# A change to a kernel

A Trainium2 kernel in Tile. Each change is traced through the code before it is run; then its result is given, and at the end why.

## The inputs

From the reference program:

~~~python
kernel_name = 'mk_xattn_ffn_d2_seqx_r4_1a9d7b'
~~~

The reference program's inputs, by name, type and shape:

~~~text
x: float32 [4, 512, 512]
ctx_1024: float32 [4, 512, 256]
L0_xattn_in_proj_w: float32 [512, 256]
L0_xattn_conv_w: float32 [512, 4]
L0_xattn_conv_b: float32 [512]
L0_xattn_x_proj_w: float32 [48, 512]
L0_xattn_dt_proj_w: float32 [512, 16]
L0_xattn_dt_proj_b: float32 [512]
L0_xattn_A_log: float32 [512, 16]
L0_xattn_D: float32 [512]
L0_ffn_gate_weight: float32 [64, 512]
L0_ffn_gate_up_proj: float32 [64, 384, 512]
L0_ffn_down_proj: float32 [64, 512, 192]
L0_ffn_similarity: float32 [64, 64]
L1_xattn_Wq: float32 [512, 2048]
L1_xattn_Wk: float32 [256, 2048]
L1_xattn_Wv: float32 [256, 2048]
L1_xattn_Wo: float32 [2048, 512]
L1_xattn_gq: float32 [128]
L1_xattn_gk: float32 [128]
L1_ffn_w1: float32 [2048, 512]
L1_ffn_w2: float32 [512, 2048]
~~~

## The kernel

This version passes the check below. Parts that the changes do not touch are left out, as marked.

~~~python
from contextlib import ExitStack
import concourse.bass as bass
import concourse.tile as tile
from concourse import mybir
from concourse._compat import with_exitstack
from concourse.masks import make_identity
F32 = mybir.dt.float32
F16 = mybir.dt.float16
BF16 = mybir.dt.bfloat16
I16 = mybir.dt.int16
I32 = mybir.dt.int32
U32 = mybir.dt.uint32
AF = mybir.ActivationFunctionType
ALU = mybir.AluOpType
AX = mybir.AxisListType
PSUM = bass.MemoryType.PSUM
DRAM = bass.MemoryType.DRAM
P = 128
B, S, DM = 4, 512, 512
NT = B * S // P
NC = DM // P
CTX = 256
EPS = 1e-5
DS, DC, DR = 16, 4, 16
NG = 4
E, TOPK, SEL, FI = 64, 8, 4, 192
THRESH = 0.5
FL = FI - P
FIRST, THREE = ((96, 4), (64, 16), (32, 42)), 42
ROOM = [2 * P + next((m for m, end in FIRST if i < end), 0) for i in range(E)]
BASE = [2 * i + min(i, THREE) for i in range(E + 1)]
ROWS = [sum(ROOM[:i]) for i in range(E + 1)]
NB = BASE[E]
# ... lines 34 to 52 stand in the diff
    t = pool.tile(shape, F32, name=f"rs_t_{tag}", tag=f"rs_t_{tag}")
    nc.scalar.activation(t, v, AF.Sqrt)
# ... lines 55 to 59 left out
def layernorm_stats(nc, pool, xs, tag):
# ... lines 61 to 63 left out
        st = pool.tile([P, 6], F32, name=f"st_{tag}", tag=f"st_{tag}")
        nc.vector.bn_stats(st, x)
        nc.vector.bn_aggr(mv[:, i, :], st)
    ve = pool.tile([P, n], F32, name=f"ve_{tag}", tag=f"ve_{tag}")
    nc.vector.tensor_scalar(ve, mv[:, :, 1], EPS, None, ALU.add)
    rstd = pool.tile([P, n], F32, name=f"rstd_{tag}", tag=f"rstd_{tag}")
    rsqrt(nc, pool, rstd, ve, tag)
# ... lines 71 to 81 stand in the diff
    def __init__(self, cm, x_all, w, dr, const, work, row, psum):
        self.cm, self.x_all, self.dr = cm, x_all, dr
        self.work, self.row, self.psum = work, row, psum
        nc = self.nc = cm.nc
        self.gwT = const.tile([P, NC, E], F32, name="gwT")
# ... lines 87 to 94 stand in the diff
        sts = self.work.tile([P, 6], F32, name="g_st")
        nc.vector.bn_stats(sts, self.x_all[:, t, :])
        mv = self.work.tile([P, 2], F32, name="g_mv")
        nc.vector.bn_aggr(mv, sts)
# ... lines 99 to 105 stand in the diff
        mv, rstd = self.s[t]
        xn = self.s[t] = self.row("xn")
        nc.vector.tensor_scalar(xn, self.x_all[:, t, :], mv[:, 0:1], rstd, ALU.subtract, ALU.mult)
        nc.sync.dma_start(self.dr["xn"][t * P:(t + 1) * P, :], xn)
    def turn(self, t):
        xn = self.s[t]
        pt = self.s[t] = self.psum([P, NC, P], "g_pt", t)
# ... lines 113 to 125 left out
        nc.vector.tensor_reduce(nmx, pl, AX.X, ALU.max, negate=True)
# ... lines 127 to 132 left out
        top = self.work.tile([P, TOPK], F32, name="g_top")
# ... lines 134 to 142 left out
def ssm_phase(ctx, cm, x_all, w, kv, dr):
    tc, nc = cm.tc, cm.nc
    pool = {n: ctx.enter_context(tc.tile_pool(name=f"a_p{n}", bufs=n)) for n in (1, 2, 3, 4, 5, 6)}
    cp = ctx.enter_context(tc.tile_pool(name="a_const", bufs=1))
    small = ctx.enter_context(tc.tile_pool(name="a_small", bufs=2))
    dp = ctx.enter_context(tc.tile_pool(name="a_dram", bufs=1, space=DRAM))
    ps = ctx.enter_context(tc.tile_pool(name="a_ps", bufs=1, space=PSUM))
    py = ctx.enter_context(tc.tile_pool(name="a_py", bufs=1, space=PSUM))
    pda = ctx.enter_context(tc.tile_pool(name="a_pda", bufs=2, space=PSUM))
    KC = CTX // P
    NP = DS // 2
# ... lines 154 to 160 left out
    for n, shape in (("conv_w", [P, NC, DC]), ("conv_b", [P, NC]), ("D", [P, NC])):
# ... lines 162 to 167 left out
    for at, rows_ in ((slice(0, DR), slice(0, DR)), (slice(R // 2, R), slice(DR, DR + 2 * DS))):
        nc.scalar.dma_start(xpT[:, :, at],
                            w["x_proj_wT"][:, rows_].rearrange("(c p) k -> p c k", p=P))
    dtT = cp.tile([DR + 1, DM], F32, name="dtT")
    nc.scalar.dma_start(dtT[0:DR, :], w["dt_proj_wT"])
    nc.scalar.dma_start(dtT[DR:, :], w["dt_proj_b"])
    nc.scalar.activation(negA, negA, AF.Exp)
# ... lines 175 to 180 stand in the diff
    def load_ctx(b, again=False):
        t = pool[2].tile([P, KC, S + DC - 1], F32, name="ctxb")
        nc.vector.memset(t[:, :, 0:DC - 1], 0.0)
        nc.sync.dma_start(t[:, :, DC - 1:],
# ... lines 185 to 188 left out
        st[b] = dict(ctx=t, w=[], u=[], gz=[], delta=[], du=[], bb=[], cb=[],
                     mv=small.tile([P, NC, 2], F32, name="mv"))
    def load_wcv(b, c):
        t = pool[2].tile([P, KC, DC, P], F32, name="wcvc")
# ... lines 193 to 197 left out
            s["pin"] = ps.tile([P, S], F32, name="pin")
        for i in parts:
            k, j = divmod(i, DC)
            nc.tensor.matmul(s["pin"], s["w"][c][:, k, j, :], s["ctx"][:, k, j:j + S], start=i == 0,
                             stop=i == KC * DC - 1)
# ... lines 203 to 208 left out
        pin = (ps if c % 2 else py).tile([P, S], F32, name="pin0", tag="pa" if c % 2 else "yT")
        for k in range(KC):
            nc.tensor.matmul(pin, winT[:, k, c * P:(c + 1) * P], s["ctx"][:, k, DC - 1:],
                             start=k == 0, stop=k == KC - 1)
# ... lines 213 to 240 left out
        ve = small.tile([P, NC], F32, name="ve_a")
        nc.gpsimd.tensor_scalar(ve, s["mv"][:, :, 1], EPS, None, ALU.add)
        s["rstd"] = small.tile([P, NC], F32, name="rstd_a")
        nc.gpsimd.tensor_tensor(s["rstd"], ve, half, ALU.pow)
# ... lines 245 to 262 left out
    def rows(b, g):
        for name, row in (("bb", g * NG), ("cb", DS + g * NG)):
            t = pool[4].tile([P, NG, S], F32, name=name, tag=name)
            nc.sync.dma_start(
                t, bc_dram[b, row:row + NG, :].unsqueeze(0).to_broadcast([P, NG, S]))
            st[b][name].append(t)
# ... lines 269 to 273 left out
        e, wt = (pool[1].tile([P, S], F32, name=n) for n in ("e", "wt"))
        s["e"], s["wt"] = e, wt
        nc.scalar.activation(e, pdt, AF.Abs)
        nc.scalar.activation(e, e, AF.Exp, scale=-1.0)
        nc.scalar.activation(wt, e, AF.Identity, bias=cm.ones[:, 0:1])
# ... lines 279 to 285 left out
        e, wt, ln = s["e"], s["wt"], s["ln"]
# ... lines 287 to 299 left out
        cols = slice(g * HG * HD, (g + 1) * HG * HD)
        wvs[n // (S // P)] = t = pool[2].tile([P, KC, HG * HD], F32, name="Wv")
        nc.sync.dma_start(t, w["Wv"][:, cols].rearrange("(k p) e -> p k e", p=P))
    def values(b, n, Wv):
        g, kc = divmod(n, S // P)
        pv = pvs[b, n] = ps.tile([P, HG * HD], F32, name="pv")
        at = slice(DC - 1 + kc * P, DC - 1 + (kc + 1) * P)
        for k in range(KC):
            nc.tensor.matmul(pv, st[b]["ctx"][:, k, at], Wv[:, k, :], start=k == 0,
# ... lines 309 to 315 stand in the diff
    dBus, dAs, hcs, yTs = {}, {}, {}, {}
    def inputs(q):
# ... lines 318 to 363 left out
        pg = ps.tile([P, NC, P], F32, name="pgz", tag="pa")
# ... lines 365 to 376 left out
    def ahead(b, s):
# ... lines 378 to 400 left out
        if s == 20 and b + 1 < B:
            start(b + 1)
        if s == 20 and b + 1 == B:
# ... lines 404 to 423 stand in the diff
        load_wcv(b, 1)
    load_ctx(0)
# ... lines 426 to 444 left out
    start(1)
    load_wv(0)
# ... lines 447 to 454 stand in the diff
        if i == 3:
            direct(b, c)
# ... lines 457 to 464 left out
        late = 6 if c == NC - 1 or q < NP else 1
        if i == late + 1:
            take_gate(b, c)
        if b + 1 < B:
# ... lines 469 to 488 stand in the diff
def bmid(ap, n):
    return ap.unsqueeze(1).to_broadcast([ap.shape[0], n, ap.shape[1]])
@with_exitstack
def moe_phase(ctx, cm, x_all, w, kv, dr, out):
    tc, nc = cm.tc, cm.nc
    keep = ctx.enter_context(tc.tile_pool(name="b_keep", bufs=1))
    dp = ctx.enter_context(tc.tile_pool(name="b_dram", bufs=1, space=DRAM))
    y_dram = dp.tile([ROWS[E], DM], F32, name="y_dram")
    z_dram = dp.tile([NOV * P, DM], F32, name="z_dram")
    r = dict(wk=keep.tile([P, NT, TOPK], F32, name="wk"),
             pos=keep.tile([P, NT, TOPK], I32, name="pos"),
             tok=keep.tile([P, 3, E], I32, name="tok"),
             widx=keep.tile([P, E], I32, name="widx"),
             nov=keep.tile([E, 1], F32, name="nov"),
             room=keep.tile([E, 1], F32, name="room"),
             many=keep.tile([1, 1], I32, name="many"))
# ... lines 505 to 513 stand in the diff
    with tc.manual_schedule():
        attend(cm, x_all, w, kv, y_dram, r["wk"], r["pos"], tern, out)
@with_exitstack
def combine(ctx, cm, x_all, y_dram, wk, pos):
    gp = ctx.enter_context(cm.tc.tile_pool(name="b_comb", bufs=8))
    for t in range(NT):
        for k in range(TOPK):
            combine_slot(cm, gp, x_all, y_dram, wk, pos, t, k)
def combine_slot(cm, pool, x_all, y_dram, wk, pos, t, k):
    nc = cm.nc
    yg = gather(nc, pool, "yg", DM, y_dram[:, :], pos[:, t, k:k + 1])
# ... lines 525 to 531 stand in the diff
    ps = ctx.enter_context(tc.tile_pool(name="r_ps", bufs=1, space=PSUM))
    pt2 = ctx.enter_context(tc.tile_pool(name="r_pt", bufs=2, space=PSUM))
    vec, gp, act, pe = nc.vector, nc.gpsimd, nc.scalar, nc.tensor
    plan = Plan()
    LOW, SL = 11, TOPK
    HALF = NT // 2
# ... lines 538 to 584 stand in the diff
        z = router.top(t)
        vec.tensor_scalar(m48[:, t], z[:, 1:, 0:E], 0.0, None, ALU.is_lt)
    def count(t):
# ... lines 588 to 624 left out
        lane = c["lane"][0:E, :]
# ... lines 626 to 650 left out
    codes = r["codes"] = more.tile([P, NT, E], F32, name="codes")
    top = r["top"] = more.tile([P, NT, TOPK], F32, name="slot_codes")
    def code(h):
        at = slice(h * HALF, (h + 1) * HALF)
# ... lines 655 to 658 left out
    col = cp.tile([P, NT, TOPK], I16, name="slot_col")
    lin = cp.tile([P, NT, TOPK], I16, name="slot_lin")
    def decode(h):
        at = slice(h * HALF, (h + 1) * HALF)
        v = p2.tile([P, HALF, TOPK], I32, name="v")
        vec.tensor_scalar(v, top[:, at, :], -1.0, None, ALU.add)
        for out, op, by in ((col, ALU.arith_shift_right, 7), (lin, ALU.bitwise_and, P - 1)):
# ... lines 666 to 670 left out
        vec.tensor_tensor(ol, bmid(lin[:, t, :], P), c["lin"], ALU.is_equal)
        ob = p2.tile([P, 3 * E, SL], F16, name="ob")
        vec.tensor_tensor(ob, bmid(col[:, t, :], 3 * E), c["col"].rearrange("p a e k -> p (a e) k"),
                          ALU.is_equal)
        ot = p2.tile([P, P, SL], F16, name="ot")
        act.activation(ot, ol, AF.Copy, scale=c["tok"][:, t:t + 1])
# ... lines 677 to 679 left out
            c["list"] = pt2.tile([P, 3 * E], F32, name="plist", tag="pt")
# ... lines 681 to 691 left out
        cnt = r["count"] = more.tile([E, 1], F32, name="count")
        vec.tensor_reduce(cnt, d, AX.X, ALU.add)
        key = cp.tile([E, 1], F32, name="key")
        vec.tensor_scalar(key, cnt, float(E), c["lane"][0:E, :], ALU.mult, ALU.subtract)
        ks = cp.tile([E, E], F32, name="keys")
# ... lines 697 to 700 left out
        c["at"] = cp.tile([E, E], F16, name="at")
        vec.tensor_scalar(c["at"], c["e"][0:E, :], place, None, ALU.is_equal)
# ... lines 703 to 705 left out
        rows = cp.tile([P, E], F32, name="rows")
        vec.tensor_scalar(rows, pp, float(P), c["lane"], ALU.mult, ALU.add)
        vec.tensor_copy(r["widx"], rows)
    def to_places():
# ... lines 710 to 712 left out
        for a in range(3):
            pe.transpose(pl[:, a, :], ls[:, a, :], c["ident"])
        lT = cp.tile([E, 3, P], F16, name="lT")
        act.copy(lT, pl)
        pk = ps.tile([P, 3, E], F32, name="ptok", tag="big1")
# ... lines 718 to 738 stand in the diff
                plan.at(PACE * t + d, mask, t)
            else:
                plan.at(PACE * t + d, getattr(router, name), t)
        plan.at(PACE * t + 8.4, count, t)
        if t % HALF == HALF - 1:
            plan.at(PACE * t + 8.6, take_mask, t // HALF)
    T = PACE * (NT - 1) + 8.4
    plan.at(T + 0.7, mapping)
# ... lines 747 to 808 stand in the diff
        if self.sq is None:
            return
        i, sq = self.sq
        pss = self.psum([P, self.KB], "kpss")
        for j in range(self.KB):
            self.nc.tensor.matmul(pss[:, j:j + 1], sq[:, j * P:(j + 1) * P], self.cm.ones[:, 0:1],
                                  start=True, stop=True)
        self.sq, self.pss = None, (i, pss)
    def take(self):
        if self.pss is None:
            return
# ... lines 820 to 826 stand in the diff
    t = pool.tile([P, width], F32, name=name)
    nc.gpsimd.indirect_dma_start(out=t[0:n, :], out_offset=None, in_=table,
                                 in_offset=bass.IndirectOffsetOnAxis(ap=index, axis=0))
    return t
class Expert:
    def __init__(self, cm, wp, sp, ps, pg, po, w, xn_dram):
        self.cm, self.nc = cm, cm.nc
# ... lines 834 to 848 stand in the diff
        for j, n in enumerate(s["n"]):
            pt = self.ps.tile([P, NC, P], F32, name="pt")
            for c in range(NC):
                nc.tensor.transpose(pt[:, c, 0:n], s["xg"][j][0:n, c * P:(c + 1) * P],
                                    self.cm.ident[0:n, 0:n])
            out = s["xT"][:, :, j * P:j * P + n]
            (nc.vector.tensor_copy if j == 1 else nc.scalar.copy)(out, pt[:, :, 0:n])
    def gate_up(self, s):
        nc, n = self.nc, sum(s["n"])
        pgs = []
        for m in range(3):
            pg = self.pg.tile([P, 3 * P], F32, name="pg")
            for c in range(NC):
                nc.tensor.matmul(pg[:, 0:n], s["wg"][:, c, m * P:(m + 1) * P], s["xT"][:, c, 0:n],
                                 start=c == 0, stop=c == NC - 1)
            pgs.append(pg)
        sg = self.sp.tile([P, 2, 3 * P], F32, name="sg")
        h = s["h"] = self.sp.tile([P, 2, 3 * P], F32, name="h")
        nc.scalar.activation(sg[:, 0, 0:n], pgs[0][:, 0:n], AF.Silu)
        nc.scalar.activation(sg[FL:, 1, 0:n], pgs[1][0:FL, 0:n], AF.Silu)
        nc.vector.tensor_tensor(h[FL:, 1, 0:n], sg[FL:, 1, 0:n], pgs[1][FL:, 0:n], ALU.mult)
        nc.vector.tensor_tensor(h[:, 0, 0:n], sg[:, 0, 0:n], pgs[2][:, 0:n], ALU.mult)
        n = s["n"][0]
        nc.scalar.copy(h[0:FL, 1, 0:n], h[FL:, 1, 0:n])
    def down(self, s, outs):
        nc = self.nc
        pos = []
        for j, n in enumerate(s["n"]):
            po = self.po.tile([P, DM], F32, name="po")
            nc.tensor.matmul(po[0:n, :], s["h"][:, 0, j * P:j * P + n], s["wd"][:, 0, :],
                             start=True, stop=False)
            pos.append(po)
        for j, n in enumerate(s["n"]):
            half = slice(0, FL) if j == 0 else slice(FL, P)
            nc.tensor.matmul(pos[j][0:n, :], s["h"][half, 1, j * P:j * P + n],
                             s["wd"][half, 1, :], start=False, stop=True)
        for j, (n, po, out) in enumerate(zip(s["n"], pos, outs)):
# ... lines 886 to 923 stand in the diff
    c = {}
    codes, chosen = r["codes"], r["chosen"]
    wt = r["weights"] = pool.tile([P, NT, E], F32, name="wt")
    tmp = pool.tile([P, NT, E], F32, name="slot_tmp")
    LOW = 11
    top = pool.tile([P, NT, TOPK], F32, name="slot_top")
# ... lines 930 to 933 left out
        for (m, end), less in zip(FIRST[1:], [m for m, _ in FIRST[2:]] + [0]):
# ... lines 935 to 940 left out
        vec.tensor_tensor(nov, r["count"], room, ALU.subtract)
# ... lines 942 to 944 left out
        first = c["first"] = pool.tile([E, 1], F32, name="s_first")
        vec.tensor_scalar(first, place, float(2 * P), None, ALU.mult)
        for (m, end), less in zip(FIRST, [m for m, _ in FIRST[1:]] + [0]):
# ... lines 948 to 950 left out
        gp.iota(i, pattern=[[0, 1]], base=0, channel_multiplier=1 << LOW)
        e = c["lane"] = pool.tile([E, 1], F32, name="s_e")
# ... lines 953 to 959 left out
        vec.tensor_copy(r["many"], pp)
# ... lines 961 to 967 left out
    def load():
        nc.sync.dma_start(wt, dr["z"][:, :, 0, 0:E].rearrange("t p e -> p t e"))
# ... lines 970 to 979 left out
        at = slice(q * NC, (q + 1) * NC)
        pt = ps.tile([E, NC, P], F32, name="pwT", tag="pt")
# ... lines 982 to 989 left out
    def inside(n):
# ... lines 991 to 994 left out
        elif n == 2:
            vec.tensor_tensor(codes, codes, bmid(c["first"], NT), ALU.add)
        elif n == 3:
            vec.tensor_tensor(codes, codes, tmp, ALU.mult)
# ... lines 999 to 1032 stand in the diff
    vec, gp = nc.vector, nc.gpsimd
    cp = ctx.enter_context(tc.tile_pool(name="o_const", bufs=1))
    p2 = ctx.enter_context(tc.tile_pool(name="o_p2", bufs=2))
    shape = [P, NT, TOPK]
    def iota(shape, name, pattern, mult=0, dtype=F32):
        t = cp.tile(shape, I32, name=f"o_{name}_i")
        gp.iota(t, pattern=pattern, base=0, channel_multiplier=mult)
        f = cp.tile(shape, dtype, name=f"o_{name}")
        vec.tensor_copy(f, t)
        return f
# ... lines 1043 to 1046 left out
    tokf = iota([P, NT], "tok", [[P, NT]], mult=1)
    lane = iota([P, 1], "lane", [[0, 1]], mult=1)
    tok = cp.tile([P, NOV], I32, name="o_tok")
    widx = cp.tile([P, NOV], I32, name="o_widx")
    with tc.tile_pool(name="o_ps", bufs=1, space=PSUM) as ps:
        ends = []
# ... lines 1053 to 1075 left out
        vec.tensor_scalar(v, r["top"], -1.0, None, ALU.add)
# ... lines 1077 to 1079 left out
        ef, inner, over, wo, row = (cp.tile(shape, F32, name=f"o_{n}")
                                    for n in ("ef", "inner", "over", "wo", "row"))
# ... lines 1082 to 1094 left out
        vec.tensor_scalar(inner, r["top"], 0.5, None, ALU.is_ge)
# ... lines 1096 to 1107 left out
        for name, op, by in (("blk", ALU.arith_shift_right, 7), ("lin", ALU.bitwise_and, P - 1)):
# ... lines 1109 to 1124 left out
        done = cp.tile([E, NOV], F32, name="o_done")
# ... lines 1126 to 1149 left out
class Ternary:
    def __init__(self, cm, keep, w):
        self.cm, self.w = cm, w
        self.out = [keep.tile([P, NC * DH], BF16, name=f"w{n}") for n in (1, 2)]
        self.mean = [keep.tile([P, 1], F32, name=f"wmean{n}") for n in (1, 2)]
        self.identb = keep.tile([P, P], BF16, name="identb")
        self.part = [keep.tile([P, NC], F32, name=f"part{n}") for n in (1, 2)]
        self.ws = [keep.tile([P, 1], F32, name=f"ws{n}") for n in (1, 2)]
    def tasks(self, pool, ps):
        cm, nc = self.cm, self.cm.nc
        def load(n, c):
            t = pool.tile([P, DH], F32, name="wf")
            src = self.w[f"w{n + 1}T"].rearrange("(c p) o -> c p o", p=P)
            if n == 0:
                nc.sync.dma_start(t, src[c])
            else:
# ... lines 1166 to 1173 stand in the diff
            nc.vector.tensor_reduce(one, self.part[n], AX.X, ALU.add)
            pm = ps.tile([P, 1], F32, name="pm", tag="pt")
            nc.tensor.matmul(pm, cm.ones, one, start=True, stop=True)
# ... lines 1177 to 1188 stand in the diff
        return [lambda f=f, a=a: f(*a) for f, *a in calls]
def quantize(nc, out, t, scale):
    nc.vector.tensor_scalar(t, t, scale, MAGIC, ALU.mult, ALU.add)
    nc.gpsimd.tensor_scalar(out, t, -MAGIC, 1.0, ALU.add, ALU.mult)
@with_exitstack
def attend(ctx, cm, x_all, w, kv, y_dram, wk, pos, tern, out):
# ... lines 1195 to 1197 left out
    pmm = ctx.enter_context(tc.tile_pool(name="c_pmm", bufs=3, space=PSUM))
    psc = ctx.enter_context(tc.tile_pool(name="c_psc", bufs=2, space=PSUM))
    ptr = ctx.enter_context(tc.tile_pool(name="c_ptr", bufs=2, space=PSUM))
# ... lines 1201 to 1212 left out
    def fetch(n):
        for _ in range(n):
            t, k = rows.pop(0)
            ygs.append((gather(nc, pool[4], "yg", DM, y_dram[:, :], pos[:, t, k:k + 1]), t, k))
# ... lines 1217 to 1236 left out
    def turn_x(t):
        xn = st.pop(("c", t))
        pt = ptr.tile([P, NC, P], F32, name="pt")
        for c in range(NC):
            nc.tensor.transpose(pt[:, c, :], xn[:, c * P:(c + 1) * P], cm.ident)
        xnTs[t] = pool[4].tile([P, NC, P], F32, name="xnT")
        nc.scalar.copy(xnTs[t], pt)
# ... lines 1244 to 1313 left out
    def weights(n, i):
        e, tot = es[n, i]
        nc.vector.reciprocal(tot, tot)
        nc.vector.tensor_scalar(e, e, tot, None, ALU.mult)
# ... lines 1318 to 1476 left out
    def later(time, f, *a):
        steps.append((time, len(steps), f, a))
    GAP, FLIGHT = 1.25, 3.5
# ... lines 1480 to 1482 left out
    for i in range(NC):
# ... lines 1484 to 1493 left out
        if i < KB - 1:
            later(end + 18, weights, 0, i)
        if i < KB - 2:
# ... lines 1497 to 1502 stand in the diff
    load_o(0, 0)
    load_kv(3)
    for u in range(KB, len(heads) * KB + 2):
# ... lines 1506 to 1622 left out
~~~

## The check

Each version is built for the chip and then run in the instruction-level simulator with its race detector on. The run must end, and the outputs must be finite and agree with the reference within bounds. A version can fail by a data race, a semaphore race, a deadlock, NaN or inf, wrong values, a read of memory that it has not written, or a refusal by the build. The simulator fills memory that was never written with NaN and refuses most reads of bytes that still belong to an earlier tile. Tile gives a tile its slot at its first write; tiles of one tag take their slots in the order in which the code first writes them, while other ready work may be reordered; a deadlock over slots is found when the kernel is built.

## Change 1, to the kernel above

~~~diff
--- before.py
+++ after.py
@@ -34,19 +34,28 @@
 NOV = (B * S * TOPK - (P + 1)) // P
 H, HD = 16, 128
 HG = 4
-KEYS_EARLY = [(b, h) for g in range(H // HG) for b in (B - 1, 0)
-              for h in range(g * HG, (g + 1) * HG) if b or h < 8]
+KEYS_LATE = [(b, h) for b in (2, 3) for h in range(8, H)]
 DH = 2048
 RESET = 1e30
 MAGIC = 12582912.0
 class Common:
     def __init__(self, tc, pool):
         nc = tc.nc
-        self.tc, self.nc = tc, nc
+        self.tc, self.nc, self.pool = tc, nc, pool
         self.ident = pool.tile([P, P], F32, name="ident")
         make_identity(nc, self.ident)
         self.ones = pool.tile([P, P], F32, name="ones")
         nc.vector.memset(self.ones, 1.0)
+        self.half = pool.tile([P, 1], F32, name="mhalf")
+        nc.vector.memset(self.half, -0.5)
+    def gains(self, w):
+        nc, pool = self.nc, self.pool
+        g = pool.tile([HD, 2], F32, name="gains")
+        nc.scalar.dma_start(g[:, 0:1], w["gq"])
+        nc.scalar.dma_start(g[:, 1:2], w["gk"])
+        self.gkq = pool.tile([HD, 1], F32, name="gkq")
+        nc.gpsimd.tensor_tensor(self.gkq, g[:, 0:1], g[:, 1:2], ALU.mult)
+        nc.gpsimd.tensor_scalar(self.gkq, self.gkq, HD ** -0.5, None, ALU.mult)
 def rsqrt(nc, pool, out, v, tag):
     shape = list(out.shape)
     r = pool.tile(shape, F32, name=f"rs_r_{tag}", tag=f"rs_r_{tag}")
@@ -71,11 +80,15 @@
     return mv, rstd
 class Plan:
     def __init__(self):
-        self.steps = []
+        self.steps, self.count, self.now = [], 0, 0
     def at(self, time, f, *a):
-        self.steps.append((time, len(self.steps), f, a))
+        self.steps.append((time, self.count, f, a))
+        self.count += 1
     def run(self):
-        for *_, f, a in sorted(self.steps, key=lambda x: x[:2]):
+        while self.steps:
+            step = min(self.steps, key=lambda x: x[:2])
+            self.steps.remove(step)
+            self.now, _, f, a = step
             f(*a)
 class Gate:
     W = E + SEL
@@ -87,8 +100,6 @@
         nc.sync.dma_start(self.gwT, w["gate_wT"].rearrange("(c p) e -> p c e", p=P))
         self.four = const.tile([P, TOPK], F32, name="four")
         nc.vector.memset(self.four, 2.0)
-        self.half = const.tile([P, 1], F32, name="ghalf")
-        nc.vector.memset(self.half, -0.5)
         self.s = {}
     def stats(self, t):
         nc = self.nc
@@ -99,7 +110,7 @@
         ve = self.work.tile([P, 1], F32, name="g_ve")
         nc.gpsimd.tensor_scalar(ve, mv[:, 1:2], EPS, None, ALU.add)
         rstd = self.work.tile([P, 1], F32, name="g_rstd")
-        nc.gpsimd.tensor_tensor(rstd, ve, self.half, ALU.pow)
+        nc.gpsimd.tensor_tensor(rstd, ve, self.cm.half, ALU.pow)
         self.s[t] = mv, rstd
     def norm(self, t):
         nc = self.nc
@@ -175,6 +186,7 @@
     nc.vector.tensor_scalar(negA, negA, -1.0, -1e-27, ALU.mult, ALU.min)
     half = cp.tile([P, NC], F32, name="half")
     nc.vector.memset(half, -0.5)
+    cm.gains(w)
     bc_dram = dp.tile([B, R // 2, S], F32, name="bc_dram")
     wcv_dram = dp.tile([P, KC, DC, DM], F32, name="wcv_dram")
     st = {}
@@ -309,7 +321,7 @@
                              stop=k == KC - 1)
     def take_values(b, n):
         g, kc = divmod(n, S // P)
-        v = pool[2].tile([P, HG * HD], F32, name="v")
+        v = pool[1].tile([P, HG * HD], F32, name="v")
         nc.scalar.copy(v, pvs.pop((b, n)))
         nc.sync.dma_start(kv["v"][b, g, :, kc, :], v)
     seq = [(b, c, i) for b in range(B) for c in range(NC) for i in range(NP)]
@@ -404,20 +416,39 @@
             load_ctx(0, again=True)
         if s in (26, 28, 30, 31):
             rows(b, (26, 28, 30, 31).index(s))
-    keys = Keys(cm, w, kv, cp, small, lambda n: pool[1].tile([P, S], F32, name=f"k_{n}",
-                                                             tag={"sq": "e", "kT": "wt"}[n]),
-                lambda shape, name: ps.tile(shape, F32, name=name,
-                                            tag={"pk": "pin", "kpss": "pa"}[name]),
-                lambda b: (st[b]["ctx"], DC - 1), lambda: pool[2].tile([P, KC, HG * HD], F32,
-                                                                       name="k_w", tag="wcvc"))
-    jobs = list(KEYS_EARLY)
-    chunks = list(dict.fromkeys(h // HG for _, h in jobs))
-    def some_keys(s):
-        if s not in (1, 5, 9, 13, 17, 21, 24, 30):
-            b, h = jobs.pop(0)
-            keys.task(b, h)
-            if jobs and jobs[0][1] // HG != h // HG and chunks:
-                keys.load(chunks.pop(0))
+    def key_bank(shape, name):
+        last = keys.batch == 0 and name == "pk"
+        return ps.tile(shape, F32, name=name, tag="pin" if last else "pa")
+    keys = Keys(cm, w, kv, small, lambda n: pool[1].tile([P, S], F32, name=f"k_{n}",
+                                                         tag={"sq": "e", "kT": "wt"}[n]),
+                key_bank, lambda b: (st[b]["ctx"], DC - 1))
+    def key_steps(b, s, ends):
+        if 1 <= b < B - 1:
+            for j, at in enumerate((3, 6, 11, 14)):
+                if not ends and s == at - 3:
+                    keys.load(j, j + 1, pool[2], "k_w")
+                if not ends and s == at + 3:
+                    keys.take()
+                if ends and s == at:
+                    keys.task(b + 1, j)
+                if ends and s == at + 1:
+                    keys.evict()
+                if ends and s == at + 2:
+                    keys.squares()
+        if b == B - 2 and ends and s in (18, 22):
+            h = s - 18
+            keys.load(h, h + HG, pool[2], "wcvc")
+        if b == B - 1:
+            h = s // 2
+            if not ends and s % 2:
+                keys.take()
+            if ends and s % 2:
+                keys.evict()
+            if ends and s % 2 == 0:
+                keys.squares()
+                keys.task(0, h)
+                if h in (HG, 2 * HG):
+                    keys.load(h + HG, h + 2 * HG, pool[2], "wcvc")
     def start(b):
         load_ctx(b)
         load_wcv(b, 0)
@@ -447,8 +478,8 @@
     SL = NC * NP
     for q, (b, c, i) in enumerate(seq):
         inputs(q + 2)
-        keys.evict()
         decays(q + 1)
+        key_steps(b, q % SL, False)
         if i == 2 and q > 2:
             result(*seq[q - 3][:2])
         scan(q)
@@ -469,20 +500,17 @@
             ahead(b + 1, q % SL)
         if i == late:
             gate(b, c)
-        if b == B - 2 and q % SL in (18, 22):
-            keys.load(chunks.pop(0))
         if q % 8 == 2 and q + 8 < len(seq):
             load_wv(q // 2 + 4)
-        if q % SL % 2 == 0:
+        if q % 2:
             values((b + 1) % B, q % SL // 2, wvs[q // 8])
-        else:
-            take_values((b + 1) % B, q % SL // 2)
+        elif q > 0:
+            take_values(*last)
+        last = (b + 1) % B, q % SL // 2
         sums(q - 1)
-        if b == B - 1:
-            some_keys(q % SL)
+        key_steps(b, q % SL, True)
     sums(len(seq) - 1)
-    assert not jobs
-    keys.evict()
+    take_values(*last)
     keys.squares()
     keys.take()
     result(B - 1, NC - 1)
@@ -505,9 +533,12 @@
     tern = Ternary(cm, keep, w)
     with ExitStack() as es:
         more = es.enter_context(tc.tile_pool(name="b_more", bufs=1))
-        with tc.manual_schedule():
-            route(cm, x_all, w, kv, dr, r, more)
-        experts(cm, w, kv, dr, y_dram, r, tern, more)
+        keys = Keys(cm, w, kv, es.enter_context(tc.tile_pool(name="b_small", bufs=2)), None, None,
+                    None)
+        with tc.manual_schedule(), tc.tile_pool(name="e_w", bufs=4) as wp:
+            ex = Experts(cm, w, dr, y_dram, r, wp)
+            route(cm, x_all, w, kv, dr, r, more, keys, ex)
+            ex.run(tern, more, keys, kv)
         many = nc.values_load(r["many"][0:1, 0:1], min_val=0, max_val=NOV)
         with tc.If(many > 0):
             rest(cm, x_all, w, dr["xn"], z_dram, r, many)
@@ -525,7 +556,7 @@
     nc.vector.scalar_tensor_tensor(x_all[:, t, :], yg, wk[:, t, k:k + 1], x_all[:, t, :],
                                    ALU.mult, ALU.add)
 @with_exitstack
-def route(ctx, cm, x_all, w, kv, dr, r, more):
+def route(ctx, cm, x_all, w, kv, dr, r, more, keys, ex):
     tc, nc = cm.tc, cm.nc
     cp = ctx.enter_context(tc.tile_pool(name="r_const", bufs=1))
     p2 = ctx.enter_context(tc.tile_pool(name="r_p2", bufs=2))
@@ -538,47 +569,47 @@
     c = {}
     def small_psum(shape, dtype=F32):
         return ps.tile(shape, dtype, name="psmall")
-    def consts():
-        def iota(shape, name, pattern, base=0, mult=0, dtype=I32, pool=cp):
-            t = pool.tile(shape, dtype, name=name)
-            gp.iota(t, pattern=pattern, base=base, channel_multiplier=mult)
-            return t
-        def cast(t, name, dtype=F32):
-            f = cp.tile(list(t.shape), dtype, name=name)
-            act.copy(f, t)
-            return f
-        c["e"] = cast(iota([P, E], "ie_i", [[1, E]]), "ie")
-        c["lane"] = cast(iota([P, 1], "lane_i", [[0, 1]], mult=1), "lane")
-        c["tok"] = cast(iota([P, NT], "tok_i", [[P, NT]], mult=1), "tokf")
-        c["col"] = iota([P, 3, E, SL], "col", [[1, 3], [16, E], [0, SL]], dtype=I16)
-        c["lin"] = iota([P, P, SL], "lin", [[1, P], [0, SL]], dtype=I16)
-        c["bias"] = cast(iota([1, HALF, E], "bias_i", [[0, HALF], [1 << LOW, E]]), "bias", BF16)
+    def iota(shape, name, pattern, mult=0, dtype=I32):
+        t = cp.tile(shape, dtype, name=name)
+        gp.iota(t, pattern=pattern, base=0, channel_multiplier=mult)
+        return t
+    def cast(t, name, dtype=F32):
+        f = c[name] = cp.tile(list(t.shape), dtype, name=name)
+        act.copy(f, t)
+    def ones():
         c["ones"] = cp.tile([P, P], F16, name="ones16")
-        vec.memset(c["ones"], 1.0)
+        gp.memset(c["ones"], 1.0)
         c["onesb"] = cp.tile([1, P], BF16, name="onesb")
-        vec.memset(c["onesb"], 1.0)
-        c["ident"] = cast(cm.ident, "ident16", F16)
-        before = cp.tile([P, P], F32, name="before")
-        gp.affine_select(out=before, in_=cm.ones, pattern=[[1, P]], compare_op=ALU.is_gt, fill=0.0,
-                         base=0, channel_multiplier=-1)
-        c["before"] = cast(before, "before16", F16)
+        gp.memset(c["onesb"], 1.0)
+        cast(cm.ident, "ident", F16)
+    def likes():
         gp.affine_select(out=sim, in_=sim, pattern=[[1, E]], compare_op=ALU.not_equal, fill=1.0,
                          base=0, channel_multiplier=-1)
+    def made(name, shape, pattern, mult=0, dtype=F32):
+        t = iota(shape, f"{name}_i", pattern, mult)
+        plan.at(plan.now + 5, cast, t, name, dtype)
+    def before():
+        t = cp.tile([P, P], F32, name="before_i")
+        gp.affine_select(out=t, in_=cm.ones, pattern=[[1, P]], compare_op=ALU.is_gt, fill=0.0,
+                         base=0, channel_multiplier=-1)
+        plan.at(plan.now + 5, cast, t, "before", F16)
+    def lanes():
         c["lanes"] = cp.tile([E, P], F16, name="lanes")
         act.copy(c["lanes"], c["lane"][0:E, :].to_broadcast([E, P]))
+    def rows_16():
+        c["col"] = iota([P, 3, E, SL], "col", [[1, 3], [16, E], [0, SL]], dtype=I16)
+    def lanes_16():
+        c["lin"] = iota([P, P, SL], "lin", [[1, P], [0, SL]], dtype=I16)
+    for time, f, *a in ((3, ones), (8, likes), (10, made, "e", [P, E], [[1, E]]),
+                        (11, made, "lane", [P, 1], [[0, 1]], 1),
+                        (12, made, "tok", [P, NT], [[P, NT]], 1), (14, before),
+                        (15, made, "bias", [1, HALF, E], [[0, HALF], [1 << LOW, E]], 0, BF16),
+                        (20, lanes), (25, rows_16), (33, lanes_16)):
+        plan.at(time, f, *a)
     sim = cp.tile([E, E], F32, name="sim")
     nc.sync.dma_start(sim, w["similarity"])
     router = Gate(cm, x_all, w, dr, cp, p2, lambda n: p2.tile([P, DM], F32, name=f"g_{n}"),
                   lambda shape, name, t: pt2.tile(shape, F32, name=name, tag="pt"))
-    ctxT = cp.tile([P, CTX // P, B * S], F32, name="k_ctx")
-    nc.sync.dma_start(ctxT, w["ctxT"].rearrange("(k p) s -> p k s", p=P))
-    turns = [0]
-    def key_psum(shape, name):
-        turns[0] += name == "pk"
-        return ps.tile(shape, F32, name=name, tag=f"pk{turns[0] % 2}" if name == "pk" else name)
-    keys = Keys(cm, w, kv, cp, p2, lambda n: p2.tile([P, S], F32, name=f"k_{n}"), key_psum,
-                lambda b: (ctxT, b * S),
-                lambda: p2.tile([P, CTX // P, HG * HD], F32, name="k_w"))
     m48 = r["m48"] = more.tile([P, NT, 2, E], F16, name="m48")
     mT = cp.tile([E, NT, P], F16, name="mT")
     def mask(t):
@@ -718,21 +749,7 @@
         for a in range(3):
             pe.matmul(pk[:, a, :], lT[:, a, :], c["at"], start=True, stop=True)
         vec.tensor_copy(r["tok"], pk)
-    PACE = 3
-    jobs = [(b, h) for g in range(H // HG) for b in range(B) for h in range(g * HG, (g + 1) * HG)
-            if (b, h) not in KEYS_EARLY]
-    left = [sum(h // HG == g for _, h in jobs) for g in range(H // HG)]
-    keys.load(0)
-    keys.load(1)
-    def some_keys():
-        b, h = jobs.pop(0)
-        keys.evict()
-        keys.task(b, h)
-        g = h // HG
-        left[g] -= 1
-        if left[g] == 0 and g + 2 < H // HG:
-            keys.load(g + 2)
-    plan.at(0.1, consts)
+    PACE = 2.7
     for t in range(NT):
         for name, d in zip(Gate.STEPS, (0, 2, 2.7, 3.8, 5.5, 7.2)):
             if name == "top":
@@ -747,62 +764,48 @@
     for h in range(2):
         plan.at(T + 4 + h * 0.7, remap, h)
         plan.at(T + 6 + h * 1.5, ranks, h)
-        plan.at(T + 7.5 + h * 4, code, h)
-        plan.at(T + 11 + h * 4, decode, h)
-    plan.at(T + 8, totals)
-    plan.at(T + 10.5, places)
-    plan.at(T + 12, weight_rows)
-    U = T + 17
+        plan.at(T + 7.5 + h * 2.5, code, h)
+        plan.at(T + 9 + h * 2.5, decode, h)
+    U = T + 10.5
+    plan.at(U + 1, totals)
+    plan.at(U + 5, places)
+    plan.at(U + 6, weight_rows)
+    plan.at(U + 7, ex.load_weights, 0)
+    plan.at(U + 7, ex.load_weights, 1)
     for t in range(NT):
-        plan.at(U + 1.7 * t, onehots, t)
-        plan.at(U + 1.7 * t + 3, tokens, t)
-    V = U + 1.7 * NT + 4
-    plan.at(V, to_places)
-    times = [PACE * t + 3.3 for t in range(1, NT, 2)]
-    times += [T + 0.8 + 3.5 * i for i in range(int((V - T) / 3.5))]
-    times += [V + 1 + i for i in range(len(jobs) - len(times))]
-    for time in times:
-        plan.at(time, some_keys)
+        plan.at(U + 2.6 * t, onehots, t)
+        plan.at(U + 2.6 * t + 3, tokens, t)
+    plan.at(U + 2.6 * NT + 4, to_places)
     plan.run()
-    keys.evict()
-    keys.squares()
-    keys.take()
 class Keys:
     KC = CTX // P
     KB = S // P
-    def __init__(self, cm, w, kv, const, small, row, psum, ctx, weights):
-        nc = cm.nc
-        self.cm, self.nc, self.w, self.kv = cm, nc, w, kv
-        self.small, self.row, self.psum, self.ctx, self.weights = small, row, psum, ctx, weights
-        gains = const.tile([HD, 2], F32, name="gains")
-        nc.sync.dma_start(gains[:, 0:1], w["gq"])
-        nc.sync.dma_start(gains[:, 1:2], w["gk"])
-        self.gkq = const.tile([HD, 1], F32, name="gkq")
-        nc.gpsimd.tensor_tensor(self.gkq, gains[:, 0:1], gains[:, 1:2], ALU.mult)
-        nc.gpsimd.tensor_scalar(self.gkq, self.gkq, HD ** -0.5, None, ALU.mult)
+    def __init__(self, cm, w, kv, small, row, psum, ctx, direct=False):
+        self.cm, self.nc, self.w, self.kv = cm, cm.nc, w, kv
+        self.small, self.row, self.psum, self.ctx, self.direct = small, row, psum, ctx, direct
         self.wk = {}
         self.pk = self.sq = self.pss = None
-    def load(self, g):
-        t = self.wk[g] = self.weights()
-        self.nc.sync.dma_start(t, self.w["Wk"][:, g * HG * HD:(g + 1) * HG * HD].rearrange(
-            "(k p) e -> p k e", p=P))
+    def load(self, h0, h1, pool, tag):
+        t = pool.tile([P, self.KC, (h1 - h0) * HD], F32, name="k_w", tag=tag)
+        self.nc.sync.dma_start(t, self.w["Wk"][:, h0 * HD:h1 * HD].rearrange("(k p) e -> p k e",
+                                                                             p=P))
+        for h in range(h0, h1):
+            self.wk[h] = t[:, :, (h - h0) * HD:(h - h0 + 1) * HD]
     def task(self, b, h):
-        self.squares()
         ctx, at = self.ctx(b)
+        self.batch = b
         pk = self.psum([HD, S], "pk")
-        cols = slice(h % HG * HD, (h % HG + 1) * HD)
         for k in range(self.KC):
-            self.nc.tensor.matmul(pk, self.wk[h // HG][:, k, cols], ctx[:, k, at:at + S],
-                                  start=k == 0, stop=k == self.KC - 1)
+            self.nc.tensor.matmul(pk, self.wk[h][:, k, :], ctx[:, k, at:at + S], start=k == 0,
+                                  stop=k == self.KC - 1)
         self.pk = b, h, pk
     def evict(self):
-        self.take()
         if self.pk is None:
             return
         b, h, pk = self.pk
         sq, kT = self.row("sq"), self.row("kT")
         self.nc.scalar.activation(sq, pk, AF.Square)
-        self.nc.scalar.activation(kT, pk, AF.Copy, scale=self.gkq)
+        self.nc.scalar.activation(kT, pk, AF.Copy, scale=self.cm.gkq)
         self.nc.sync.dma_start(self.kv["k"][b, h], kT)
         self.pk, self.sq = None, (b * H + h, sq)
     def squares(self):
@@ -820,7 +823,13 @@
         i, pss = self.pss
         ms = self.small.tile([P, self.KB], F32, name="k_ms")
         self.nc.scalar.activation(ms, pss, AF.Copy, bias=EPS, scale=1.0 / HD)
-        self.nc.sync.dma_start(self.kv["ms"][:, i * self.KB:(i + 1) * self.KB], ms)
+        rows = slice(i * self.KB, (i + 1) * self.KB)
+        if self.direct:
+            rk = self.small.tile([P, self.KB], F32, name="k_rk")
+            self.nc.gpsimd.tensor_tensor(rk, ms, self.cm.half.to_broadcast([P, self.KB]), ALU.pow)
+            self.nc.sync.dma_start(self.kv["r"][rows, :].rearrange("n p -> p n"), rk)
+        else:
+            self.nc.sync.dma_start(self.kv["ms"][:, rows], ms)
         self.pss = None
 def gather(nc, pool, name, width, table, index):
     n = index.shape[0]
@@ -834,15 +843,20 @@
         self.wp, self.sp, self.ps, self.pg, self.po = wp, sp, ps, pg, po
         self.w, self.xn_dram = w, xn_dram
     def load(self, widx, toks):
-        nc, s = self.nc, {}
+        s = {}
+        self.load_rows(s, toks)
+        self.load_weights(s, widx)
+        return s
+    def load_rows(self, s, toks):
         s["n"] = [t.shape[0] for t in toks]
-        s["xg"] = [gather(nc, self.wp, f"xg{min(j, 1)}", DM, self.xn_dram[:, :], t)
+        s["xg"] = [gather(self.nc, self.wp, f"xg{min(j, 1)}", DM, self.xn_dram[:, :], t)
                    for j, t in enumerate(toks)]
+    def load_weights(self, s, widx):
+        nc = self.nc
         s["wg"] = gather(nc, self.wp, "wg", NC * 2 * FI, self.w["gate_up"], widx).rearrange(
             "p (c f) -> p c f", c=NC)
         s["wd"] = gather(nc, self.wp, "wd", 2 * DM, self.w["down"], widx).rearrange(
             "p (j h) -> p j h", j=2)
-        return s
     def turn_x(self, s):
         nc = self.nc
         s["xT"] = self.sp.tile([P, NC, 3 * P], F32, name="xT")
@@ -886,38 +900,82 @@
             yo = self.sp.tile([P, DM], F32, name="yo")
             (nc.scalar.copy if j == 1 else nc.vector.tensor_copy)(yo[0:n, :], po[0:n, :])
             nc.sync.dma_start(out, yo[0:n, :])
-@with_exitstack
-def experts(ctx, cm, w, kv, dr, y_dram, r, tern, more):
-    tc, nc = cm.tc, cm.nc
-    wp = ctx.enter_context(tc.tile_pool(name="e_w", bufs=4))
-    sp = ctx.enter_context(tc.tile_pool(name="e_s", bufs=2))
-    ps = ctx.enter_context(tc.tile_pool(name="e_ps", bufs=2, space=PSUM))
-    pg = ctx.enter_context(tc.tile_pool(name="e_pg", bufs=3, space=PSUM))
-    po = ctx.enter_context(tc.tile_pool(name="e_po", bufs=3, space=PSUM))
-    ex = Expert(cm, wp, sp, ps, pg, po, w, dr["xn"])
-    tp = ctx.enter_context(tc.tile_pool(name="e_t", bufs=2))
-    tasks = slot_tasks(cm, dr, kv, r, more, ps) + tern.tasks(tp, ps)
-    st = {}
-    every = E / len(tasks)
-    done = 0
-    def blocks(i):
-        return [(j, min(P, ROOM[i] - j * P)) for j in range(BASE[i + 1] - BASE[i])]
-    def rows(i):
-        ends = list(range(ROWS[i], ROWS[i + 1], P)) + [ROWS[i + 1]]
-        return zip(ends, ends[1:])
-    for i in range(E + 2):
+class Experts:
+    def __init__(self, cm, w, dr, y_dram, r, wp):
+        self.cm, self.w, self.dr, self.y_dram, self.r, self.wp = cm, w, dr, y_dram, r, wp
+        self.st = [{} for _ in range(E)]
+        self.ex = Expert(cm, wp, None, None, None, None, w, dr["xn"])
+    def load_weights(self, i):
         if i < E:
-            st[i] = ex.load(r["widx"][:, i:i + 1],
-                            [r["tok"][0:n, j, i:i + 1] for j, n in blocks(i)])
-            ex.turn_x(st[i])
-        if 1 <= i <= E:
-            ex.gate_up(st[i - 1])
-        if i >= 2:
-            ex.down(st.pop(i - 2), [y_dram[r0:r1, :] for r0, r1 in rows(i - 2)])
-        while tasks and i >= 2 and done <= (i - 2) / every:
-            tasks.pop(0)()
-            done += 1
-    assert not tasks
+            self.ex.load_weights(self.st[i], self.r["widx"][:, i:i + 1])
+    def load_rows(self, i):
+        if i < E:
+            self.ex.load_rows(self.st[i], [
+                self.r["tok"][0:min(P, ROOM[i] - j * P), j, i:i + 1]
+                for j in range(BASE[i + 1] - BASE[i])])
+    def run(self, tern, more, keys, kv):
+        with ExitStack() as es:
+            self.run_in(es, tern, more, keys, kv)
+    def run_in(self, ctx, tern, more, keys, kv):
+        cm, ex, st = self.cm, self.ex, self.st
+        tc = cm.tc
+        ex.sp = ctx.enter_context(tc.tile_pool(name="e_s", bufs=2))
+        ex.ps = ctx.enter_context(tc.tile_pool(name="e_ps", bufs=2, space=PSUM))
+        ex.pg = ctx.enter_context(tc.tile_pool(name="e_pg", bufs=3, space=PSUM))
+        ex.po = ctx.enter_context(tc.tile_pool(name="e_po", bufs=3, space=PSUM))
+        tp = ctx.enter_context(tc.tile_pool(name="e_t", bufs=2))
+        kp = ctx.enter_context(tc.tile_pool(name="e_k", bufs=1))
+        tasks = key_tasks(keys, self.w, kp, ex.ps)
+        slots, norms = slot_tasks(cm, self.dr, kv, self.r, more, ex.ps)
+        tasks += slots + tern.tasks(tp, ex.ps) + norms
+        many = len(tasks)
+        done = 0
+        self.load_rows(0)
+        self.load_rows(1)
+        for i in range(E + 2):
+            self.load_rows(i + 2)
+            self.load_weights(i + 2)
+            if i < E:
+                ex.turn_x(st[i])
+            if 1 <= i <= E:
+                ex.gate_up(st[i - 1])
+            if i >= 2:
+                ends = list(range(ROWS[i - 2], ROWS[i - 1], P)) + [ROWS[i - 1]]
+                ex.down(st[i - 2], [self.y_dram[r0:r1, :] for r0, r1 in zip(ends, ends[1:])])
+                while tasks and done < (i - 1) * many / E:
+                    tasks.pop(0)()
+                    done += 1
+        assert not tasks
+def key_tasks(keys, w, pool, ps):
+    nc = keys.nc
+    left = [(1, h) for h in range(H)] + [(b, h) for b in (2, 3) for h in range(HG, 2 * HG)]
+    ctx = {}
+    keys.row = lambda n: pool.tile([P, S], F32, name=f"k_{n}")
+    keys.psum = lambda shape, name: ps.tile(shape, F32, name=name, tag="pt")
+    keys.ctx = lambda b: (ctx[b], 0)
+    def load(b0, h0, b, h):
+        if b != b0:
+            t = ctx[b] = pool.tile([P, CTX // P, S], F32, name="k_ctx")
+            nc.sync.dma_start(t, w["ctxT"][:, b * S:(b + 1) * S].rearrange("(k p) s -> p k s",
+                                                                           p=P))
+        if h // HG != h0 // HG:
+            keys.load(h // HG * HG, (h // HG + 1) * HG, pool, "k_w")
+    def task(n):
+        keys.take()
+        keys.squares()
+        keys.task(*left[n])
+        keys.evict()
+        if n + 1 < len(left):
+            load(*left[n], *left[n + 1])
+    def end(n):
+        if n == 0:
+            keys.take()
+            keys.squares()
+        else:
+            keys.take()
+    calls = [(load, -1, -1, *left[0])] + [(task, n) for n in range(len(left))]
+    calls += [(end, 0), (end, 1)]
+    return [lambda f=f, a=a: f(*a) for f, *a in calls]
 def slot_tasks(cm, dr, kv, r, pool, ps):
     nc = cm.nc
     vec, gp, act, pe = nc.vector, nc.gpsimd, nc.scalar, nc.tensor
@@ -999,34 +1057,57 @@
     def tops(q):
         for t in range(q * NC, (q + 1) * NC):
             vec.max(top[:, t, :], codes[:, t, :])
-    def weight(k):
-        vec.tensor_tensor(tmp, codes, top[:, :, k:k + 1].to_broadcast([P, NT, E]), ALU.is_equal)
-        vec.tensor_tensor(tmp, tmp, wt, ALU.mult)
-        vec.tensor_reduce(r["wk"][:, :, k:k + 1], tmp, AX.X, ALU.add)
+    def weight(k, n):
+        if n == 0:
+            vec.tensor_tensor(tmp, codes, top[:, :, k:k + 1].to_broadcast([P, NT, E]),
+                              ALU.is_equal)
+        elif n == 1:
+            vec.tensor_tensor(tmp, tmp, wt, ALU.mult)
+        else:
+            vec.tensor_reduce(r["wk"][:, :, k:k + 1], tmp, AX.X, ALU.add)
     def finish():
         f = pool.tile([P, NT, TOPK], F32, name="s_f")
         vec.tensor_scalar(f, top, 0.5, None, ALU.is_ge)
         vec.tensor_tensor(r["wk"], r["wk"], f, ALU.mult)
         vec.tensor_scalar(f, top, -1.0, 0.0, ALU.add, ALU.max)
         vec.tensor_copy(r["pos"], f)
-    def key_norms(n):
-        cols = B * H * (S // P)
-        if n == 0:
-            c["rk"] = pool.tile([P, cols], F32, name="krk")
-            nc.sync.dma_start(c["rk"], kv["ms"][:, :])
+    KB = S // P
+    late = {b * H + h for b, h in KEYS_LATE}
+    cols = []
+    for k in range(B * H + 1):
+        if k < B * H and k not in late:
+            if not cols or cols[-1][1] < k * KB:
+                cols.append([k * KB, k * KB])
+            cols[-1][1] += KB
+    n = sum(c1 - c0 for c0, c1 in cols)
+    def key_norms(step):
+        if step == 0:
+            c["rk"] = pool.tile([P, n], F32, name="krk")
+            at = 0
+            for c0, c1 in cols:
+                nc.sync.dma_start(c["rk"][:, at:at + c1 - c0], kv["ms"][:, c0:c1])
+                at += c1 - c0
+        elif step == 1:
             rsqrt(nc, pool, c["rk"], c["rk"], "k")
-            return
-        pt = ps.tile([P, P], F32, name="kpt", tag="pt")
-        pe.transpose(pt, c["rk"][:, (n - 1) * P:n * P], cm.ident)
-        rows = pool.tile([P, P], F32, name="krows")
-        act.copy(rows, pt)
-        nc.sync.dma_start(kv["r"][(n - 1) * P:n * P, :], rows)
+        else:
+            a0, a1 = (step - 2) * P, min((step - 1) * P, n)
+            pt = ps.tile([P, P], F32, name="kpt", tag="pt")
+            pe.transpose(pt[0:a1 - a0, :], c["rk"][:, a0:a1], cm.ident)
+            rows = pool.tile([P, P], F32, name="krows")
+            act.copy(rows[0:a1 - a0, :], pt[0:a1 - a0, :])
+            at = 0
+            for c0, c1 in cols:
+                lo, hi = max(at, a0), min(at + c1 - c0, a1)
+                if lo < hi:
+                    nc.sync.dma_start(kv["r"][c0 + lo - at:c0 + hi - at, :],
+                                      rows[lo - a0:hi - a0, :])
+                at += c1 - c0
     calls = [(load,), (rooms,), (many,), (row, "limit"), (row, "first"), (weigh, 0), (weigh, 1)]
     calls += [(inside, n) for n in range(4)] + [(tops, q) for q in range(NT // NC)]
     calls += [(remap, q) for q in range(NT // NC)]
-    calls += [(weight, k) for k in range(TOPK)] + [(finish,)]
-    calls += [(key_norms, n) for n in range(1 + B * H * (S // P) // P)]
-    return [lambda f=f, a=a: f(*a) for f, *a in calls]
+    calls += [(weight, k, i) for k in range(TOPK) for i in range(3)] + [(finish,)]
+    norms = [(key_norms, i) for i in range(2 + -(-n // P))]
+    return [[lambda f=f, a=a: f(*a) for f, *a in part] for part in (calls, norms)]
 @with_exitstack
 def rest(ctx, cm, x_all, w, xn_dram, z_dram, r, many):
     tc, nc = cm.tc, cm.nc
@@ -1166,8 +1247,14 @@
                 nc.sync.dma_start(t.rearrange("p (k o) -> p k o", k=NC),
                                   src[c * NC:(c + 1) * NC].rearrange("k p o -> p k o"))
             return t
+        loads = [(n, c) for n in range(2) for _ in range(2) for c in range(NC)]
+        ready = []
+        def fetch():
+            if loads:
+                ready.append(load(*loads.pop(0)))
         def add(n, c):
-            nc.vector.tensor_reduce(self.part[n][:, c:c + 1], load(n, c), AX.X, ALU.add,
+            fetch()
+            nc.vector.tensor_reduce(self.part[n][:, c:c + 1], ready.pop(0), AX.X, ALU.add,
                                     apply_absolute_value=True)
         def mean(n):
             one = pool.tile([P, 1], F32, name="wone")
@@ -1177,12 +1264,13 @@
             nc.vector.tensor_scalar(self.mean[n], pm, 1.0 / (DM * DH), EPS, ALU.mult, ALU.max)
             nc.vector.reciprocal(self.ws[n], self.mean[n])
         def round_(n, c):
-            t = load(n, c)
+            fetch()
+            t = ready.pop(0)
             nc.vector.tensor_scalar(t, t, self.ws[n], 1.0, ALU.mult, ALU.min)
             nc.vector.tensor_scalar(t, t, -1.0, MAGIC, ALU.max, ALU.add)
             nc.scalar.activation(self.out[n][:, c * DH:(c + 1) * DH], t, AF.Copy, bias=-MAGIC)
         nc.vector.tensor_copy(self.identb, cm.ident)
-        calls = []
+        calls = [(fetch,)]
         for n in range(2):
             calls += [(add, n, c) for c in range(NC)] + [(mean, n)]
             calls += [(round_, n, c) for c in range(NC)]
@@ -1497,6 +1585,25 @@
             later(end + 19, turn, 0, i)
     for n in range(3):
         later(4 + 2 * n, norm_k, n)
+    ctx_k = {b: pool[1].tile([P, CTX // P, S], F32, name="k_ctx", tag=tag)
+             for b, tag in ((2, "hq"), (3, "Th"))}
+    for b, t in ctx_k.items():
+        nc.sync.dma_start(t, w["ctxT"][:, b * S:(b + 1) * S].rearrange("(k p) s -> p k s", p=P))
+    keys = Keys(cm, w, kv, small, lambda n: pool[7].tile([P, S], F32, name=f"k_{n}", tag="oT"),
+                lambda shape, name: (pav if name == "kpss" else psc).tile(
+                    shape, F32, name=name, tag="po" if name == "kpss" else "psc"),
+                lambda b: (ctx_k[b], 0), direct=True)
+    first, end = KEYS_LATE[0][1], KEYS_LATE[-1][1] + 1
+    keys.load(first, end, pool[1], "hid")
+    def some_keys(b, h):
+        keys.squares()
+        keys.task(b, h)
+        keys.take()
+        keys.evict()
+    for i, (b, h) in enumerate(KEYS_LATE):
+        later(2 + 2.8 * i, some_keys, b, h)
+    later(2 + 2.8 * len(KEYS_LATE), keys.squares)
+    later(2 + 2.8 * len(KEYS_LATE), keys.take)
     for *_, f, a in sorted(steps, key=lambda x: x[:2]):
         f(*a)
     load_q(2)
~~~

### Trace

1. Hunks in order:
- Constants and `Common`: `KEYS_LATE` (16 pairs), `half`, `gains`/`gkq`.
- `Plan.run` pops the minimum, so steps can be added while it runs; `Gate` uses `cm.half`.
- SSM: `v` goes to `pool[1]`; `key_bank` uses PSUM tags `pa`/`pin` of the one-buffer `ps`; `key_steps` runs in b=1, 2, 3; `values` and `take_values` move.
- MoE: `e_w` opens around `route`; constants are made on a schedule; route times change.
- `Keys`: per-head weights, `direct`.
- `Experts`: loads two ahead, under `manual_schedule`.
- `key_tasks`: `e_k` bufs=1, PSUM tag `pt`.
- `slot_tasks`: split weight steps, partial norms.
- `Ternary.fetch`: one load ahead. `attend`: late keys in tags `hq`, `Th`, `hid`, `oT`, `po`, `psc`.

2. Is every (b,h) computed once? SSM b=1,2 gives `keys.task(b + 1, j)`: (2,0..3), (3,0..3), 8 pairs. b=3 gives (0,0..15), 16. `left` gives (1,0..15), (2,4..7), (3,4..7), 24. `KEYS_LATE` gives (2,8..15), (3,8..15), 16. The sum is 64 = B*H, with no overlap.

3. Values. SL = 4*8 = 32. At q=1 `values(1, 0, wvs[0])` runs; at q=2 `take_values(*last)` takes (1,0), since `last` is set after the call. At q=31 values (1,15) are written and q=32 takes them. q=127 is taken after the loop. One `pv` is live at a time.

4. Context and weights in the SSM phase. `ahead(b+1, 20)` calls `start(b+2)`, so ctx 2 exists through b=1 and ctx 3 through b=2; in b=2 `load_ctx(0, again=True)` serves b=3. `k_w` loads at s=0,3,8,11 precede tasks at 3,6,11,14. Tag `wcvc`: heads 0-3 at s=18, 4-7 at s=22 of b=2; in b=3, heads 8-11 load after task 4 (heads 0-3 done), 12-15 after task 8 (heads 4-7 done). Two slots suffice.

5. Bank `pa` (bufs=1) in b=1,2: pk is written at s=3 end and evicted at s=4 end; kpss is written at s=5 end and taken at s=6 start, then the next pk comes at s=6 end. The gate holds `pgz` from i=1 to i=2 (s=1,9,17) and from s=30 to 31. No overlap with 3..6, 6..9 (kpss taken at s=9 start, before `gate` at s=9), 11..14, 14..17. Other users inside `ahead`, and the lives of `e`/`wt`, lie in unprinted lines.

6. Bank `pa` in b=3. Here `pk` takes `pin`, since `keys.batch == 0`; kpss takes `pa`. Squares run at the end of even s, take at the start of odd s. Gate at s=1: take comes first, then `gate`; `take_gate` at s=2 is mid-step, before the squares at its end. Clean; 9 and 17 likewise.

7. Last chunk, c=3: `late = 6 if c == NC - 1`. At s=30, `if i == late: gate(b, c)` runs, filling `pgz` under tag `pa`. At the end of the same step `key_steps(b, 30, True)` calls `keys.squares()`; sq of head 14 exists (task s=28, evict s=29), so kpss with tag `pa` is first written here. `take_gate` runs only at i=7, s=31. Is `pgz` already released? If its reader is `take_gate`, no.

8. Follow the order. PE: the kpss matmul waits for the release of `pgz`. ScalarE at s=31: `key_steps(..., False)` calls `keys.take()`, `activation(ms, pss, ...)`, which waits for kpss. `take_gate` is coded after it. If it reads `pgz` on ScalarE, that read sits behind `keys.take` in what the Trainium skill (PSUM page) calls a strict FIFO queue: kpss waits for pgz's reader, which waits for take, which waits for kpss. That is a cycle. If it reads on VectorE, there is an escape. The body of `take_gate` is not printed.

9. What did the removed guard do? `some_keys` skipped s in (1, 5, 9, 13, 17, 21, 24, 30), and its `task` began with `squares()`. The gate steps are exactly 1, 9, 17, 30, all skipped, and the irregular 30 matches `late = 6`. The new schedule avoids the first three by parity but keeps 30. The guard is therefore gone for one step.

10. Expert slots, `e_w` bufs=4. At iteration i: `load_weights(i + 2)`, then `gate_up(i-1)`, `down(i-2)`. wg live: i-1..i+2 = 4. xg: 3. wd live: i-2..i+2 = 5. So wd(4) at i=2 waits for `down(st[0])`, coded later. Only the GpSimd queue blocks; xg(2) and wg(2) were issued at i=0, and `down(0)` runs on PE, ScalarE, VectorE and the sync queue, not on GpSimd. Per engine no cycle closes; a builder that needs the release before it in total order would stop here.

11. Key tasks in experts. kpss holds one of two `pt` slots between tasks; pk is evicted within its task and `turn_x` copies each pt before the next, so one free slot serves. `end(0)`, `end(1)` drain. `load(-1,-1,1,0)`: -1//4 = -1 differs from 0, so weights load. (1,15)->(2,4) loads both; (2,7)->(3,4) keeps heads 4-7. Tasks: done < 64*many/64 at i=65, so all run.

12. Norms. `cols` = [0,160], [192,224], n=192, steps 0..3. Step 3: a0=128, a1=192; rows 0:32 go to r[128:160], rows 32:64 to r[192:224]. Shapes agree; late rows come from the `direct` path, a [128,4] tile to 4 rows.

13. Route. `ones` at 3 and `likes` at 8 precede count at 8.4; `lane` is cast at 16, `before` at 19, `bias` at 20, all before T = 48.9. decode(0) at T+9 precedes onehots(0) at T+10.5; weight_rows at U+6 precedes `load_weights` at U+7. Whether `count` needs `before` earlier is unprinted. Engines are legal: GpSimd memset, iota and pow are all in SBUF.

14. Ternary: 16 loads for 16 pops; at most two `wf` live on bufs=2. In `attend`, `some_keys` does squares, task, take, evict: kpss is taken in the same call. Lives of the borrowed tags are unprinted.

15. Weighing: coverage, shapes, norms and prefetch close. Two slot orders remain, with `pgz`/kpss on `pa` at s=30 of the last batch first, then wd's fifth tile on four slots. Both would end as a slot deadlock at build. Neither is certain, since `take_gate`'s engine is unseen, but the lost skip of s=30 points that way. The forecast is a deadlock, by a modest margin over a pass.

Verdict before the run: it deadlocks (chance of passing: 46 in 100).

### Result

The version deadlocked.

~~~text
DeadlockException: Deadlock detected!
Tile kpss_3939 (needed by I-3940, InstMatmult from kernel.py::817) is waiting for a slot of tag 'pa' of pool 'a_ps' (bufs=1); all of that tag's slots are held by pgz_3923.
If the tiles on a line above must be live at the same time, raise bufs= for their tag or give some of them another tag.
  line 1726, in kernel: with tile.TileContext(nc) as tc:
~~~

## Trying a fix

Steps 7 to 9 name the fault: in the last batch at s=30, kpss_3939 asks for the only slot of 'pa' while pgz_3923 holds it. That square must move behind take_gate at s=31, yet ahead of the evict that replaces keys.sq.

~~~diff
--- before.py
+++ after.py
@@ -443,8 +443,12 @@
             if not ends and s % 2:
                 keys.take()
+            if ends and s == SL - 1:
+                keys.squares()
+                keys.take()
             if ends and s % 2:
                 keys.evict()
             if ends and s % 2 == 0:
-                keys.squares()
+                if s != SL - 2:
+                    keys.squares()
                 keys.task(0, h)
                 if h in (HG, 2 * HG):
~~~

At the end of s=31 take_gate has been coded, so kpss follows it on 'pa', as in the kernel before the change. Head 14 is squared and taken before evict; head 15 still drains after the loop. The early take at s=31 finds nothing. No tile is added. The first fault may have hidden others: the fifth wd on four slots, or the borrowed tags in attend. A pass is somewhat likelier than not. Chance of passing: 64 in 100.

The patched version passed the check.

The run confirms that moving head 14's squares from s = 30 to the end of s = 31 closes the deadlock, and that no second fault stops the check. It does not show which engine `take_gate` reads on, and the patched version was not run on a chip. The patch cures the fault for the check and drops no key. It gives up the gap between head 14's squares and its take, which now stand together before `evict`.

## Why change 1 failed

By the section on the check, a tile gets its slot at its first write. A first write to a one-slot tag therefore waits for the holder's release, and that release must not stand behind work that needs the new tile. Before the change, `some_keys` skipped s = 30, so no squares were first written on `pa` between `gate` and `take_gate`; the next ones came at the end of s = 31.

On a chip. The build stops while the instructions are being ordered, so no program exists and nothing reaches a chip.

The trace in hindsight. Steps 7 and 8 decided it: `pgz` and `kpss` share the single `pa` slot at s = 30, with `keys.take()` coded before `take_gate`. Step 9 found the lost skip of 30. One sentence of step 15 proves false: "Both would end as a slot deadlock at build" does not hold for `wd`.

Step 8's FIFO link rests on the left-out body of `take_gate`; the result fits it without proving its engine. Its VectorE escape is unproven too: PE work coded after the `kpss` matmul is held with it, and VectorE may need that work before `take_gate`. Step 5 passes over a printed `pa` user, `pin0` for odd c, whose reader is left out.

Step 10's count "xg: 3" is also false for the tag `xg1`. The first 42 experts have three blocks each, and blocks 1 and 2 both take that tag, so six `xg1` tiles are asked for on four slots before `turn_x` of expert 0 is coded.

Step 10's doubt, a fifth `wd` on four slots, is settled: the patched version keeps those lines and builds. A release coded later is therefore not enough by itself for a deadlock.

To carry over. When a change re-times work that shares a one-buffer PSUM tag, list the holder's fill and release steps for every chunk, including one with a different offset such as `late = 6`. Where a new tile of that tag is first written between them, check that the release does not stand, on any engine, behind that write or behind work that waits for it.
